# A change to a kernel

A Trainium2 kernel in Tile for eight cores. Each change is traced through the code before it is run; then its result is given, and at the end why.

## The inputs

From the reference program:

~~~python
kernel_name = 'mk_adaln_d1_jaxref_r4_0bc225'
~~~

The reference program's inputs, by name, type and shape, before any split over the cores:

~~~text
L0_attn_x: bfloat16 [8, 2048, 256]
L0_attn_w_qkv: bfloat16 [256, 1536]
L0_attn_b_qkv: bfloat16 [1536]
L0_attn_w_fc: bfloat16 [512, 256]
L0_attn_b_fc: bfloat16 [256]
L0_attn_gamma: bfloat16 [256]
L0_attn_beta: bfloat16 [256]
L0_ffn_W_r: bfloat16 [256, 256]
L0_ffn_W_k: bfloat16 [256, 256]
L0_ffn_W_v: bfloat16 [256, 256]
L0_ffn_mu_r: bfloat16 [256]
L0_ffn_mu_k: bfloat16 [256]
L0_c: bfloat16 [8, 256]
L0_wmod: bfloat16 [256, 1536]
~~~

## The kernel

This version passes the check below.

~~~python
import concourse.bass as bass
from concourse import mybir
from concourse.libnrt import PhysicalAddress, get_dma_mask_from_physical, logical_to_physical_core_id
BF = mybir.dt.bfloat16
F32 = mybir.dt.float32
A = mybir.ActivationFunctionType
O = mybir.AluOpType
AX = mybir.AxisListType
ET = mybir.EngineType
ALL = ("core_a", "core_b", "hbm")
NP = 8
NARM = 512
DL = 0.25
def input_shard_spec():
    return {"L0_attn_x": (ALL, None, None), "L0_c": (ALL, None)}
def kernel(tc, ins, outs):
    nc = tc.nc
    V, S, G, PE = nc.vector, nc.scalar, nc.gpsimd, nc.tensor
    out = outs[0]
    x = ins["L0_attn_x"]
    xv = x[0].rearrange("(b j p) d -> b p j d", p=128, j=2)
    xq = x[0].rearrange("(q j p) d -> q p j d", p=128, j=4)
    ov = out.rearrange("b (u j p) d -> u p b j d", p=128, j=2)
    with tc.sbuf_pool(name="cst", bufs=1) as cst, tc.sbuf_pool(name="wk", bufs=3) as wk, \
            tc.sbuf_pool(name="wk6", bufs=6) as wk6, \
            tc.psum_pool(name="ps", bufs=1) as ps:
        def C(shape, dt, name):
            return cst.tile(shape, dt, name=name)
        def P(shape, dt, name, tag, bufs):
            return ps.tile(shape, dt, name=name, tag=tag, bufs=bufs)
        X = [C([128, 4, 256], BF, f"X{q}") for q in range(4)]
        XH = [C([128, 2, 258], BF, f"XH{b}") for b in range(8)]
        XB = [C([128, 2, 256], BF, f"XB{b}") for b in range(8)]
        XT = [C([128, 2, 512], BF, f"XT{q}") for q in range(4)]
        H = [C([128, 2, 2 + 256], BF, f"H{u}") for u in range(NP)]
        every = [C([128, 7, 2, 256], BF, f"ev{u}") for u in range(NP)]
        mine = [C([128, 2, 256], BF, f"mine{u}") for u in range(NP)]
        row = lambda n: ins[n].rearrange("(o n) -> o n", o=1)
        nc.sync.dma_start(out=X[0][:, 0:2], in_=xv[0])
        nc.sync.dma_start(out=X[0][:, 2:4], in_=xv[1])
        for q in range(1, 4):
            nc.sync.dma_start(out=X[q][:], in_=xq[q])
        crow = C([1, 256], BF, "crow")
        S.dma_start(out=crow[:], in_=ins["L0_c"][:, :])
        brow = C([1, 1536], BF, "brow")
        S.dma_start(out=brow[:], in_=row("L0_attn_b_qkv"))
        bfc = C([1, 256], BF, "bfc")
        S.dma_start(out=bfc[:], in_=row("L0_attn_b_fc"))
        wm = ins["L0_wmod"].rearrange("(k p) n -> p k n", p=128)
        wmA = C([128, 2, 512], BF, "wmA")
        nc.sync.dma_start(out=wmA[:], in_=wm[:, :, 0:512])
        wmB = C([128, 2, 1024], BF, "wmB")
        nc.sync.dma_start(out=wmB[:], in_=wm[:, :, 512:1536])
        wqkv = C([128, 2, 1536], BF, "wqkv")
        nc.sync.dma_start(out=wqkv[:], in_=ins["L0_attn_w_qkv"].rearrange("(k p) n -> p k n", p=128))
        wfc = C([128, 4, 256], BF, "wfc")
        nc.sync.dma_start(out=wfc[:], in_=ins["L0_attn_w_fc"].rearrange("(k p) n -> p k n", p=128))
        gbb = C([128, 2, 256], BF, "gbb")
        for i, n in enumerate(("L0_attn_gamma", "L0_attn_beta")):
            nc.sync.dma_start(out=gbb[:, i, :], in_=row(n).broadcast_to([128, 256]))
        mu_rows = C([1, 2, 256], BF, "mu_rows")
        nc.sync.dma_start(out=mu_rows[:, 0, :], in_=row("L0_ffn_mu_r"))
        nc.sync.dma_start(out=mu_rows[:, 1, :], in_=row("L0_ffn_mu_k"))
        wf = []
        for n in ("W_r", "W_k", "W_v"):
            t = C([128, 2, 256], BF, n)
            nc.sync.dma_start(out=t[:], in_=ins[f"L0_ffn_{n}"].rearrange("(k p) n -> p k n", p=128))
            wf.append(t)
        man = tc.manual_schedule(engines={ET.PE, ET.Activation, ET.DVE, ET.Pool})
        man.__enter__()
        ones = C([128, 512], BF, "ones")
        V.memset(ones[:], 1.0)
        hcol = C([128, 4], BF, "hcol")
        V.memset(hcol[:, 0:1], 0.5)
        V.memset(hcol[:, 1:2], -1.0 / 256)
        V.memset(hcol[:, 2:3], 1.0 / (256 * DL))
        mhalf = C([128, 2], F32, "mhalf")
        V.memset(mhalf[:], -0.5)
        for b in range(8):
            V.memset(XH[b][:, :, 256:258], 1.0)
        V.memset(H[0][:, :, 0:2], 0.0)
        ident = C([128, 128], BF, "ident")
        G.memset(ident[:], 0.0)
        G.affine_select(out=ident[:], in_=ident[:], pattern=[[-1, 128]], compare_op=O.not_equal,
                        fill=1.0, base=0, channel_multiplier=1)
        bqb, bkb = C([33, 512], BF, "bqb"), C([33, 512], BF, "bkb")
        G.memset(bqb[:], 0.0)
        G.memset(bkb[:], 0.0)
        ab = C([128, 4, 128], BF, "ab")
        V.memset(ab[:], 0.0)
        jrow = C([128, 2], F32, "jrow")
        S.activation(jrow[:], mhalf[:], A.Tanh)
        def fill(n, tag="pt"):
            w = P([128, 512], F32, "fill", tag, 2)
            for _ in range(n):
                PE.matmul(w[:], ones[:, 0:128], ones[:], start=True, stop=True)
        gp = [P([128, 512], F32, f"g{k}", "pa", 2) for k in range(2)]
        sts = [C([128, 2, 6], F32, f"st{b}") for b in range(8)]
        mvs = [C([128, 2, 2], F32, f"mv{b}") for b in range(8)]
        ves = [C([128, 2], F32, f"ve{b}") for b in range(8)]
        nms = [C([128, 2], F32, f"nm{b}") for b in range(8)]
        rss = [C([128, 2], F32, f"rs{b}") for b in range(8)]
        nbs = [C([128, 2], F32, f"nb{b}") for b in range(8)]
        def xt(t):
            return X[t // 4][:, t % 4, :]
        def bn(t):
            V.bn_stats(sts[t // 2][:, t % 2, :], xt(t))
        def ag(b):
            for j in range(2):
                V.bn_aggr(mvs[b][:, j, :], sts[b][:, j, :])
        def vn(b):
            V.tensor_scalar(ves[b][:], mvs[b][:, :, 1], 1e-5, None, O.add)
            V.tensor_scalar(nms[b][:], mvs[b][:, :, 0], -1.0, None, O.mult)
            G.tensor_tensor(rss[b][:], ves[b][:], mhalf[:], O.pow)
            if b != 6:
                G.tensor_tensor(nbs[b][:], nms[b][:], rss[b][:], O.mult)
        def apply_act(t):
            b, j = t // 2, t % 2
            S.activation(XH[b][:, j, 0:256], xt(t), A.Identity, bias=nbs[b][:, j:j + 1], scale=rss[b][:, j:j + 1])
        def apply_dve(t):
            b, j = t // 2, t % 2
            V.tensor_scalar(XH[b][:, j, 0:256], xt(t), mvs[b][:, j, 0:1], rss[b][:, j:j + 1], O.subtract, O.mult)
        def gram(t):
            b, j = t // 2, t % 2
            for k in range(2):
                PE.matmul(gp[k][:, k * 128:257], XH[b][:, j, k * 128:(k + 1) * 128], XH[b][:, j, k * 128:257], start=t == 0, stop=t == 15)
        def xtr(q, tag="pt"):
            r = []
            for k in range(2):
                tp = P([128, 512], BF, "tpx", tag, 2)
                for j in range(4):
                    PE.transpose(tp[:, j * 128:(j + 1) * 128], XH[2 * q + j // 2][:, j % 2, k * 128:(k + 1) * 128], ident[:])
                r.append(tp)
            return r
        def xev(q, r, eng):
            for k in range(2):
                if eng[k] == "a":
                    S.activation(XT[q][:, k, :], r[k][:], A.Copy, bias=DL)
                else:
                    V.tensor_scalar(XT[q][:, k, :], r[k][:], DL, None, O.add)
        fill(9)
        ccol = P([128, 2], F32, "ccol", "pv", 1)
        for k in range(2):
            PE.matmul(ccol[:, k:k + 1], crow[:, k * 128:(k + 1) * 128], hcol[0:1, 0:1], start=True, stop=True)
        fill(1)
        th = C([128, 2], F32, "thc")
        sl = C([128, 2], F32, "sl")
        shl = C([128, 2, 4], BF, "shl")
        mc = C([128, 4], F32, "mc")
        ca1 = C([128, 2], F32, "ca1")
        sahl = C([128, 2, 4], BF, "sahl")
        uc = C([128, 2], F32, "uc")
        E = C([128, 2, 256], BF, "E")
        krow = C([1, 256], BF, "krow")
        V.memset(krow[:], 1.0 / (256 * DL))
        S.activation(th[:], ccol[:], A.Tanh)
        bn(0)
        bn(1)
        ag(0)
        bn(2)
        vn(0)
        bn(3)
        ag(1)
        apply_act(0)
        apply_act(1)
        bn(4)
        vn(1)
        bn(5)
        V.scalar_tensor_tensor(sl[:], th[:], 1.0, ccol[:], O.add, O.mult)
        ag(2)
        V.tensor_copy(shl[:, :, 0], sl[:])
        bn(6)
        V.tensor_tensor(shl[:, :, 1], sl[:], shl[:, :, 0], O.subtract)
        V.tensor_scalar(shl[:, :, 2], shl[:, :, 0], -DL, None, O.mult)
        vn(2)
        bn(7)
        ag(3)
        for t in range(2, 6):
            apply_act(t)
        bqf, bkf = C([1, 512], F32, "bqf"), C([1, 512], F32, "bkf")
        bps = [P([128, 512], F32, nm, "pk", 2) for nm in ("bq", "bk")]
        gz = P([128, 2, 256], F32, "gz", "pr", 1)
        gram(0)
        fill(1)
        gram(1)
        fill(1)
        gram(2)
        fill(1)
        PE.matmul(bps[0][:], ones[0:1, 0:128], brow[:, 0:512], start=True, stop=False)
        gram(3)
        PE.matmul(bps[1][:], ones[0:1, 0:128], brow[:, 512:1024], start=True, stop=False)
        mcp = P([128, 4, 2], F32, "mcp", "pv", 1)
        for a in range(4):
            for k in range(2):
                PE.matmul(mcp[:, a, :], wmA[:, k, a * 128:(a + 1) * 128], shl[:, k, 0:2], start=k == 0, stop=k == 1)
        bn(8)
        vn(3)
        bn(9)
        ag(4)
        V.tensor_reduce(mc[:], mcp[:], AX.X, O.add)
        bn(10)
        vn(4)
        V.tensor_scalar(ca1[:], mc[:, 2:4], 1.0, None, O.add)
        V.tensor_copy(sahl[:, :, 0], mc[:, 0:2])
        bn(11)
        ag(5)
        V.tensor_tensor(sahl[:, :, 1], mc[:, 0:2], sahl[:, :, 0], O.subtract)
        V.scalar_tensor_tensor(uc[:], ca1[:], -DL, mc[:, 0:2], O.mult, O.add)
        V.tensor_scalar(uc[:], uc[:], 1.0 / (256 * DL), None, O.mult)
        V.tensor_scalar(E[:, 0, :], ones[:, 0:256], uc[:, 0:1], None, O.mult)
        bn(12)
        vn(5)
        bn(13)
        ag(6)
        wkp, wqd = C([128, 2, 512], BF, "wkp"), C([128, 2, 512], BF, "wqd")
        def wscale(dst, off, k):
            V.tensor_scalar(dst[:, k, :], wqkv[:, k, off:off + 512], ca1[:, k:k + 1], None, O.mult)
        V.tensor_scalar(E[:, 1, :], ones[:, 0:256], uc[:, 1:2], None, O.mult)
        bn(14)
        vn(6)
        bn(15)
        ag(7)
        vn(7)
        gabs, gsg = C([128, 2, 256], F32, "gabs"), C([128, 2, 256], F32, "gsg")
        g2 = C([128, 2, 256], F32, "g2")
        wfm = C([128, 4], F32, "wfm")
        jk4 = C([128, 256], BF, "jk4")
        wfcc = C([128, 4, 256], BF, "wfcc")
        def wmean(p):
            V.tensor_scalar(jk4[:], wfc[:, p, :], 1.0 / 256, 0.0, O.mult, O.add, accum_out=wfm[:, p:p + 1])
        def gate(i):
            V.scalar_tensor_tensor(g2[:, i, :], gabs[:, i, :], 0.5, gsg[:, i, :], O.max, O.mult)
        wscale(wkp, 512, 0)
        apply_dve(12)
        apply_dve(13)
        wscale(wkp, 512, 1)
        apply_dve(15)
        work = []
        for i, o in ((0, 0), (1, 768)):
            for n in range(4):
                k, h = n // 2, n % 2
                work.append(lambda i=i, o=o, n=n, k=k, h=h: PE.matmul(gz[:, i, :], shl[:, k, h:h + 1].broadcast_to([128, 128]),
                                                                     wmB[:, k, o:o + 256], start=n == 0, stop=n == 3))
        for w, off in ((0, 0), (1, 512)):
            for k in range(2):
                for h in range(2):
                    work.append(lambda w=w, off=off, k=k, h=h: PE.matmul(bps[w][:], sahl[:, k, h:h + 1].broadcast_to([128, 128]),
                                                                        wqkv[:, k, off:off + 512], start=False, stop=k == 1 and h == 1))
        for t in range(4, 8):
            if t > 5:
                apply_act(t)
            gram(t)
            for _ in range(2):
                work.pop(0)()
        for t in range(8, 12):
            apply_act(t)
        S.activation(gabs[:], gz[:], A.Abs, scale=2.0)
        apply_act(14)
        V.tensor_scalar(gsg[:], gz[:], 0.0, 0.5, O.is_ge, O.subtract)
        gate(0)
        for t in range(8, 16):
            gram(t)
            work.pop(0)()
        S.activation(bqb[32:33, :], bps[0][32:33, :], A.Copy)
        fill(1)
        gs = C([128, 2, 258], BF, "gs")
        V.tensor_copy(gs[:, 0, 0:257], gp[0][:, 0:257])
        S.activation(gs[:, 1, 128:257], gp[1][:, 128:257], A.Copy)
        S.activation(bkb[0:1, :], bps[1][0:1, :], A.Copy)
        S.activation(bqf[:], bps[0][0:1, :], A.Copy)
        tb = P([128, 128], BF, "tb", "pt", 2)
        PE.transpose(tb[:], gs[:, 0, 128:256], ident[:])
        wmean(0)
        V.tensor_copy(gs[:, 1, 0:128], tb[:])
        wscale(wqd, 0, 0)
        wscale(wqd, 0, 1)
        wmean(1)
        tsb = C([128, 2, 512], BF, "tsb")
        tz = {}
        for m in (1, 0):
            t = tz[m] = P([128, 512], F32, "tz", "pt", 2)
            for k in range(2):
                PE.matmul(t[:], gs[:, k, m * 128:(m + 1) * 128], wkp[:, k, :], start=k == 0, stop=k == 1)
        rws = []
        for w in (wqd, wkp):
            rw = P([128, 512], F32, "rw", "pa", 2)
            for k in range(2):
                PE.matmul(rw[:], gs[:, k, 256:257].broadcast_to([128, 128]), w[:, k, :], start=k == 0, stop=k == 1)
            rws.append(rw)
        S.activation(tsb[:, 1, :], tz[1][:], A.Copy)
        V.tensor_copy(tsb[:, 0, :], tz[0][:])
        S.activation(bkf[:], bps[1][0:1, :], A.Copy, scale=2048.0)
        V.tensor_copy(bqb[0:1, :], rws[0][0:1, :])
        S.activation(bkb[32:33, :], rws[1][32:33, :], A.Copy)
        for k in range(2):
            V.scalar_tensor_tensor(E[:, k, k * 128:(k + 1) * 128], ident[:], ca1[:, k:k + 1],
                                   E[:, k, k * 128:(k + 1) * 128], O.mult, O.add)
        wmean(2)
        wmean(3)
        gg, gbeta = C([128, 256], BF, "gg"), C([128, 256], BF, "gbeta")
        G.tensor_tensor(gbeta[:], gbb[:, 1, :], g2[:, 0, :], O.mult)
        G.tensor_tensor(gg[:], gbb[:, 0, :], g2[:, 0, :], O.mult)
        def xb(b):
            for j in range(2):
                G.tensor_tensor(XB[b][:, j, :], xt(2 * b + j), gbeta[:], O.add)
        xb(0)
        xb(1)
        for p in range(4):
            G.tensor_scalar(wfcc[:, p, :], wfc[:, p, :], wfm[:, p:p + 1], None, O.subtract)
        xb(2)
        xb(3)
        rr = P([128, 512], F32, "rr", "pr", 1)
        for _ in range(2):
            PE.matmul(rr[:], ones[:, 0:128], ones[:], start=True, stop=True)
        scp = P([128, 4, 64], F32, "scp", "pv", 1)
        hs = [(p, h, slice(p * 128 + h * 64, p * 128 + h * 64 + 64), scp[h * 64:h * 64 + 64, p, :]) for p in range(4) for h in range(2)]
        for p, h, c, o in hs:
            for k in range(2):
                PE.matmul(o, wqd[:, k, c], tsb[:, k, c], start=p == 0 and k == 0, stop=False)
        for p, h, c, o in hs:
            PE.matmul(o, bqb[:, c], bkb[:, c], start=False, stop=False)
        for p, h, c, o in hs:
            PE.matmul(o, bqf[:, c], bkf[:, c], start=False, stop=p == 3)
        tv = []
        for h2 in range(2):
            t = P([128, 2, 256], F32, "tv", "pt", 2)
            for i in range(2):
                c = slice(1024 + (2 * h2 + i) * 128, 1024 + (2 * h2 + i + 1) * 128)
                for k in range(2):
                    PE.matmul(t[:, i, :], wqkv[:, k, c], E[:, k, :], start=k == 0, stop=False)
                PE.matmul(t[:, i, :], brow[:, c], krow[:], start=False, stop=True)
            tv.append(t)
        PE.matmul(rr[:, 0:256], ones[0:1, 0:128], bfc[:], start=True, stop=False)
        for k in range(2):
            PE.matmul(rr[:, 0:256], shl[:, k, 0:1].broadcast_to([128, 128]), wmA[:, k, 0:256], start=False, stop=False)
            PE.matmul(rr[:, 0:256], shl[:, k, 2:3].broadcast_to([128, 128]), wmA[:, k, 256:512], start=False, stop=k == 1)
        r0 = xtr(0, "pk")
        fill(1, "pa")
        mq = C([128, 4], F32, "mq")
        cb1 = C([128, 2], F32, "cb1")
        mu, mu1 = C([128, 4], F32, "mu"), C([128, 4], F32, "mu1")
        wrc, wrp = C([128, 2, 256], BF, "wrc"), C([128, 2, 256], BF, "wrp")
        wkc, wkpv = C([128, 2, 256], BF, "wkc"), C([128, 2, 256], BF, "wkpv")
        wvf = C([128, 2, 256], BF, "wvf")
        def ffn_t(a, tag, bufs):
            t = P([128, 2, 256], BF, "tpf", tag, bufs)
            for k in range(2):
                for m in range(2):
                    PE.transpose(t[:, k, m * 128:(m + 1) * 128], wf[a][:, m, k * 128:(k + 1) * 128], ident[:])
            return t
        mx, ex = C([128, 4], F32, "mx"), C([128, 4, 64], F32, "ex")
        sm, rec = C([128, 4], F32, "sm"), C([128, 4], F32, "rec")
        V.tensor_reduce(mx[:], scp[:], AX.X, O.max)
        V.tensor_tensor(ex[:], scp[:], mx[:].unsqueeze(2).broadcast_to([128, 4, 64]), O.subtract)
        S.activation(ex[:], ex[:], A.Exp, scale=0.125)
        wvt = C([128, 4, 256], BF, "wvt")
        for h2 in range(2):
            S.activation(wvt[:, 2 * h2:2 * h2 + 2, :], tv[h2][:], A.Copy)
        V.tensor_reduce(sm[:], ex[:], AX.X, O.add)
        V.reciprocal(rec[:], sm[:])
        for h in range(2):
            r = slice(h * 64, h * 64 + 64)
            V.tensor_tensor(ab[r, :, r], ex[r], rec[r].unsqueeze(2).broadcast_to([64, 4, 64]), O.mult)
        rsum, rneg = C([128, 1], F32, "rsum"), C([128, 2], F32, "rneg")
        rrs = C([128, 256], F32, "rrs")
        S.activation(rrs[:], rr[:, 0:256], A.Copy, scale=1.0 / (256 * DL), accum_out=rsum[:])
        xev(0, r0, "aa")
        dic = C([128, 2, 256], F32, "dic")
        vts = C([128, 4, 256], BF, "vts")
        vps = []
        for h2 in range(2):
            vp = P([128, 2, 256], F32, "vp", "pa", 2)
            for i in range(2):
                PE.matmul(vp[:, i, :], ab[:, 2 * h2 + i, :], wvt[:, 2 * h2 + i, :], start=True, stop=True)
            vps.append(vp)
        V.tensor_scalar(rneg[:], ca1[:], rsum[:], -1.0 / 256, O.add, O.mult)
        V.tensor_scalar(dic[:, 0, :], rrs[:], rneg[:, 0:1], None, O.add)
        V.tensor_copy(vts[:, 0:2, :], vps[0][:])
        S.activation(vts[:, 2:4, :], vps[1][:], A.Copy)
        V.tensor_scalar(dic[:, 1, :], rrs[:], rneg[:, 1:2], None, O.add)
        for k in range(2):
            V.scalar_tensor_tensor(dic[:, k, k * 128:(k + 1) * 128], ident[:], ca1[:, k:k + 1],
                                   dic[:, k, k * 128:(k + 1) * 128], O.mult, O.add)
        msb = C([128, 2, 256], BF, "msb")
        mps = []
        for k in range(2):
            mp = P([128, 256], F32, "mp", "pk", 2)
            for p in range(4):
                PE.matmul(mp[:], vts[:, p, k * 128:(k + 1) * 128], wfcc[:, p, :], start=p == 0, stop=p == 3)
            mps.append(mp)
        for k in range(2):
            V.tensor_tensor(msb[:, k, :], mps[k][:], dic[:, k, :], O.add)
        sb_c = mq[:, 0:2]
        def ffn_pe():
            mcq = P([128, 16], F32, "mcq", "pv", 1)
            for a in range(4):
                for k in range(2):
                    PE.matmul(mcq[:, 2 * a:2 * a + 2], wmB[:, k, 256 + a * 128:256 + (a + 1) * 128], shl[:, k, 0:2], start=k == 0, stop=k == 1)
            for a in range(2):
                for k in range(2):
                    c = 8 + 2 * a + k
                    PE.matmul(mcq[:, c:c + 1], mu_rows[:, a, k * 128:(k + 1) * 128], ones[0:1, 0:1], start=True, stop=True)
            return mcq, ffn_t(1, "pk", 2), ffn_t(0, "pk", 2), ffn_t(2, "pr", 1)
        def ffn_small(mcq):
            V.tensor_reduce(mq[:], mcq[:, 0:8].rearrange("p (a b) -> p a b", b=2), AX.X, O.add)
            V.tensor_copy(mu[:], mcq[:, 8:12])
            V.tensor_scalar(mu1[:], mcq[:, 8:12], -1.0, 1.0, O.mult, O.add)
            V.tensor_scalar(cb1[:], mq[:, 2:4], 1.0, None, O.add)
        def ffn_w(a, t, wc, wp):
            for k in range(2):
                S.activation(wc[:, k, :], t[:, k, :], A.Copy, scale=mu[:, 2 * a + k:2 * a + k + 1])
            for k in range(2):
                V.tensor_scalar(wp[:, k, :], t[:, k, :], mu1[:, 2 * a + k:2 * a + k + 1], None, O.mult)
        def ffn_v(t):
            gate(1)
            for k in range(2):
                V.scalar_tensor_tensor(wvf[:, k, :], t[:, k, :], 0.5, g2[:, 1, :], O.mult, O.mult)
        x1s, pks, prs, kas, ths, pys, r1s, mv2s, r2s, sss, v1s, sts2 = ({} for _ in range(12))
        v2s, nm2s, nb2s, n2s, pts, krs, pvs, pds = ({} for _ in range(8))
        def stA_pe(u):
            q, j0 = u // 2, 2 * (u % 2)
            py = pys[u] = P([128, 2, 256], F32, "py", "pa", 2)
            for i in range(2):
                for k in range(2):
                    PE.matmul(py[:, i, :], XT[q][:, k, (j0 + i) * 128:(j0 + i + 1) * 128], msb[:, k, :], start=k == 0, stop=k == 1)
        def stA_sq(u):
            ss = sss[u] = wk.tile([128, 2], F32, name="ss")
            jk = wk.tile([128, 256], BF, name="jk")
            for i in range(2):
                S.activation(jk[:], pys[u][:, i, :], A.Square, scale=1.0 / 16, accum_out=ss[:, i:i + 1])
        def stA_eps(u):
            v1 = v1s[u] = wk.tile([128, 2], F32, name="v1")
            V.tensor_scalar(v1[:], sss.pop(u)[:], 1e-6, None, O.add)
        def stA_pow(u):
            r1 = r1s[u] = wk.tile([128, 2], F32, name="r1")
            G.tensor_tensor(r1[:], v1s.pop(u)[:], mhalf[:], O.pow)
        def stB_1(u):
            py, r1 = pys.pop(u), r1s.pop(u)
            t1 = wk.tile([128, 2, 256], BF, name="t1")
            x1 = x1s[u] = wk6.tile([128, 2, 256], BF, name="x1")
            st = sts2[u] = wk.tile([128, 2, 6], F32, name="st2")
            for i in range(2):
                V.scalar_tensor_tensor(t1[:, i, :], py[:, i, :], r1[:, i:i + 1], gg[:], O.mult, O.mult)
            for i in range(2):
                V.tensor_tensor(x1[:, i, :], t1[:, i, :], XB[u][:, i, :], O.add)
        def stB_2(u):
            for i in range(2):
                V.bn_stats(sts2[u][:, i, :], x1s[u][:, i, :])
        def stB_ag(u, i):
            if i == 0:
                mv2s[u] = wk.tile([128, 2, 2], F32, name="mv2")
            V.bn_aggr(mv2s[u][:, i, :], sts2[u][:, i, :])
        def stB_v(u):
            mv = mv2s[u]
            v2 = v2s[u] = wk.tile([128, 2], F32, name="v2")
            nm = nm2s[u] = wk.tile([128, 1], F32, name="nm2")
            V.tensor_scalar(v2[:], mv[:, :, 1], 1e-5, None, O.add)
            V.tensor_scalar(nm[:], mv[:, 1, 0:1], -1.0, None, O.mult)
        def stB_pow(u):
            r2 = r2s[u] = wk.tile([128, 2], F32, name="r2")
            nb = nb2s[u] = wk.tile([128, 1], F32, name="nb2")
            G.tensor_tensor(r2[:], v2s.pop(u)[:], mhalf[:], O.pow)
            G.tensor_tensor(nb[:], nm2s.pop(u)[:], r2[:, 1:2], O.mult)
        def stC_n2(u):
            n2 = n2s[u] = wk.tile([128, 2, 256], BF, name="n2")
            mv, r2, nb, x1 = mv2s.pop(u), r2s.pop(u), nb2s.pop(u), x1s[u]
            return (lambda: V.tensor_scalar(n2[:, 0, :], x1[:, 0, :], mv[:, 0, 0:1], r2[:, 0:1], O.subtract, O.mult),
                    lambda: S.activation(n2[:, 1, :], x1[:, 1, :], A.Identity, bias=nb[:], scale=r2[:, 1:2]))
        def stC_tr(u):
            n2 = n2s.pop(u)
            pt = pts[u] = P([128, 2, 256], BF, "pth", "pt", 2)
            for i in range(2):
                for k in range(2):
                    PE.transpose(pt[:, k, i * 128:(i + 1) * 128], n2[:, i, k * 128:(k + 1) * 128], ident[:])
        def stC_h(u):
            pt = pts.pop(u)
            if u >= NP - 2:
                V.tensor_scalar(H[u][:, 1, 2:258], pt[:, 1, :], cb1[:, 1:2], sb_c[:, 1:2], O.mult, O.add)
            for k in range(1 if u >= NP - 2 else 2):
                S.activation(H[u][:, k, 2:258], pt[:, k, :], A.Identity, bias=sb_c[:, k:k + 1], scale=cb1[:, k:k + 1])
        def stC_carry(u):
            if u + 1 < NP:
                G.tensor_copy(H[u + 1][:, :, 1:2], H[u][:, :, 257:258])
        def stD_k(u):
            pk = pks[u] = P([128, 2, 256], F32, "pk", "pk", 2)
            for d in range(2):
                n = 0
                for k in range(2):
                    for w, sh in ((wkc, 0), (wkpv, 1)):
                        PE.matmul(pk[:, d, :], w[:, k, d * 128:(d + 1) * 128], H[u][:, k, 2 - sh:258 - sh], start=n == 0, stop=n == 3)
                        n += 1
        def stD_relu(u):
            kr = krs[u] = wk.tile([128, 2, 256], BF, name="kr")
            S.activation(kr[:], pks.pop(u)[:], A.Relu)
        def stD_sq(u):
            kr = krs.pop(u)
            ka = kas[u] = wk.tile([128, 2, 256], BF, name="ka")
            (V if u >= NP - 2 else G).tensor_tensor(ka[:], kr[:], kr[:], O.mult)
        def stD_r(u):
            pr = prs[u] = P([128, 2, 256], F32, "pr", "pr", 1)
            for i in range(2):
                n = 0
                for k in range(2):
                    for w, sh in ((wrc, 0), (wrp, 1)):
                        a = 2 + i * 128 - sh
                        PE.matmul(pr[:, i, :], H[u][:, k, a:a + 128], w[:, k, :], start=n == 0, stop=n == 3)
                        n += 1
        def stD_tanh(u):
            th = ths[u] = wk.tile([128, 2, 256], BF, name="th")
            S.activation(th[:], prs.pop(u)[:], A.Tanh, scale=0.5)
        def stE_pe(u):
            ka = kas.pop(u)
            pv = pvs[u] = P([128, 2, 256], F32, "pv", "pv", 1)
            for i in range(2):
                for k in range(2):
                    PE.matmul(pv[:, i, :], ka[:, k, i * 128:(i + 1) * 128], wvf[:, k, :], start=k == 0, stop=k == 1)
        def stE_pd(u):
            pd = pds[u] = wk.tile([128, 2, 256], BF, name="pd")
            V.scalar_tensor_tensor(pd[:], ths.pop(u)[:], 1.0, pvs.pop(u)[:], O.add, O.mult)
        def stE_out(u):
            V.tensor_tensor(mine[u][:], pds.pop(u)[:], x1s.pop(u)[:], O.add)
        with tc.collective(replica_groups=[list(range(8))], shared_outs=[t[:] for t in every], sems=NP,
                           alternate_barrier_sems=True) as cc:
            def send(u):
                for arm in tc.SwitchCoreId([ET.Pool, ET.SP], n=NARM):
                    r = arm.logical % 8
                    if r == 0:
                        cc.wait_entry_barrier(synchronizes=[every[u][:]])
                        cc.wait_inc(cc.sems[u], 3 * 16 + 4 * 8, acquire=[every[u][:]])
                        nc.sync.dma_start(out=ov[u][:, 0], in_=mine[u][:])
                        for i in range(2):
                            nc.sync.dma_start(out=ov[u][:, 1:8, i], in_=every[u][:, :, i])
                    else:
                        root = logical_to_physical_core_id(arm.logical - r, arm.node_id_4, trn_type="TRN2")
                        pa = PhysicalAddress.from_phys(root, node_id=arm.node_id_4)
                        mask = get_dma_mask_from_physical(arm.pa.phys, root)
                        cc.remote_dma(every[u][:, r - 1], mine[u][:], remote_sem=cc.sems[u], pid=pa.pnc,
                                      routing_id=pa.rid, dma_engine_mask=mask)
            on = lambda u: 0 <= u < NP
            on = lambda u: 0 <= u < NP
            for i in range(NP + 3):
                a, b, c, d, e = i, i - 1, i - 2, i - 3, i - 4
                late = d >= NP - 2
                if on(c):
                    n2d, n2a = stC_n2(c)
                if on(a):
                    stA_pe(a)
                    stA_sq(a)
                if on(b):
                    stB_1(b)
                if on(c):
                    n2d()
                    n2a()
                if on(b):
                    stB_2(b)
                    stB_ag(b, 0)
                if on(d):
                    stD_k(d)
                    stD_relu(d)
                if on(a):
                    stA_eps(a)
                    stA_pow(a)
                if on(b):
                    stB_ag(b, 1)
                if on(d):
                    stD_sq(d)
                if on(e):
                    stE_pe(e)
                    stE_pd(e)
                if on(b):
                    stB_v(b)
                    stB_pow(b)
                if on(c):
                    stC_tr(c)
                    stC_h(c)
                    stC_carry(c)
                if on(e):
                    stE_out(e)
                    send(e)
                if on(d):
                    stD_r(d)
                    stD_tanh(d)
                if d == NP - 1:
                    stE_pe(d)
                    stE_pd(d)
                    stE_out(d)
                    send(d)
                if i < 3:
                    xev(i + 1, xtr(i + 1), "aa")
                if i == 0:
                    mcq, tk, tr_, tv_ = ffn_pe()
                    ffn_small(mcq)
                if i == 1:
                    ffn_w(1, tk, wkc, wkpv)
                if i == 2:
                    ffn_w(0, tr_, wrc, wrp)
                    ffn_v(tv_)
                if 4 <= i + 4 < NP:
                    xb(i + 4)
        man.__exit__(None, None, None)
~~~

## The check

Each version is built for the chip and then run in the instruction-level simulator with its race detector on. The run must end, and the outputs must be finite and agree with the reference within bounds. A version can fail by a data race, a semaphore race, a deadlock, NaN or inf, wrong values, a read of memory that it has not written, or a refusal by the build. The simulator fills memory that was never written with NaN and refuses most reads of bytes that still belong to an earlier tile. Tile gives a tile its slot at its first write; tiles of one tag take their slots in the order in which the code first writes them, while other ready work may be reordered; a deadlock over slots is found when the kernel is built.

## Change 1, to the kernel above

~~~diff
--- before.py
+++ after.py
@@ -275,6 +275,9 @@
         wscale(wqd, 0, 0)
         wscale(wqd, 0, 1)
         wmean(1)
+        for k in range(1):
+            V.scalar_tensor_tensor(E[:, k, k * 128:(k + 1) * 128], ident[:], ca1[:, k:k + 1],
+                                   E[:, k, k * 128:(k + 1) * 128], O.mult, O.add)
         tsb = C([128, 2, 512], BF, "tsb")
         tz = {}
         for m in (1, 0):
@@ -292,11 +295,10 @@
         S.activation(bkf[:], bps[1][0:1, :], A.Copy, scale=2048.0)
         V.tensor_copy(bqb[0:1, :], rws[0][0:1, :])
         S.activation(bkb[32:33, :], rws[1][32:33, :], A.Copy)
-        for k in range(2):
+        for k in range(1, 2):
             V.scalar_tensor_tensor(E[:, k, k * 128:(k + 1) * 128], ident[:], ca1[:, k:k + 1],
                                    E[:, k, k * 128:(k + 1) * 128], O.mult, O.add)
         wmean(2)
-        wmean(3)
         gg, gbeta = C([128, 256], BF, "gg"), C([128, 256], BF, "gbeta")
         G.tensor_tensor(gbeta[:], gbb[:, 1, :], g2[:, 0, :], O.mult)
         G.tensor_tensor(gg[:], gbb[:, 0, :], g2[:, 0, :], O.mult)
@@ -309,18 +311,15 @@
             G.tensor_scalar(wfcc[:, p, :], wfc[:, p, :], wfm[:, p:p + 1], None, O.subtract)
         xb(2)
         xb(3)
-        rr = P([128, 512], F32, "rr", "pr", 1)
-        for _ in range(2):
-            PE.matmul(rr[:], ones[:, 0:128], ones[:], start=True, stop=True)
         scp = P([128, 4, 64], F32, "scp", "pv", 1)
         hs = [(p, h, slice(p * 128 + h * 64, p * 128 + h * 64 + 64), scp[h * 64:h * 64 + 64, p, :]) for p in range(4) for h in range(2)]
         for p, h, c, o in hs:
-            for k in range(2):
-                PE.matmul(o, wqd[:, k, c], tsb[:, k, c], start=p == 0 and k == 0, stop=False)
+            PE.matmul(o, bqf[:, c], bkf[:, c], start=p == 0, stop=False)
         for p, h, c, o in hs:
-            PE.matmul(o, bqb[:, c], bkb[:, c], start=False, stop=False)
+            for k in range(2):
+                PE.matmul(o, wqd[:, k, c], tsb[:, k, c], start=False, stop=False)
         for p, h, c, o in hs:
-            PE.matmul(o, bqf[:, c], bkf[:, c], start=False, stop=p == 3)
+            PE.matmul(o, bqb[:, c], bkb[:, c], start=False, stop=p == 3)
         tv = []
         for h2 in range(2):
             t = P([128, 2, 256], F32, "tv", "pt", 2)
@@ -330,12 +329,12 @@
                     PE.matmul(t[:, i, :], wqkv[:, k, c], E[:, k, :], start=k == 0, stop=False)
                 PE.matmul(t[:, i, :], brow[:, c], krow[:], start=False, stop=True)
             tv.append(t)
+        rr = P([128, 512], F32, "rr", "pr", 1)
         PE.matmul(rr[:, 0:256], ones[0:1, 0:128], bfc[:], start=True, stop=False)
         for k in range(2):
             PE.matmul(rr[:, 0:256], shl[:, k, 0:1].broadcast_to([128, 128]), wmA[:, k, 0:256], start=False, stop=False)
             PE.matmul(rr[:, 0:256], shl[:, k, 2:3].broadcast_to([128, 128]), wmA[:, k, 256:512], start=False, stop=k == 1)
         r0 = xtr(0, "pk")
-        fill(1, "pa")
         mq = C([128, 4], F32, "mq")
         cb1 = C([128, 2], F32, "cb1")
         mu, mu1 = C([128, 4], F32, "mu"), C([128, 4], F32, "mu1")
@@ -353,6 +352,8 @@
         V.tensor_reduce(mx[:], scp[:], AX.X, O.max)
         V.tensor_tensor(ex[:], scp[:], mx[:].unsqueeze(2).broadcast_to([128, 4, 64]), O.subtract)
         S.activation(ex[:], ex[:], A.Exp, scale=0.125)
+        wmean(3)
+        gate(1)
         wvt = C([128, 4, 256], BF, "wvt")
         for h2 in range(2):
             S.activation(wvt[:, 2 * h2:2 * h2 + 2, :], tv[h2][:], A.Copy)
@@ -409,10 +410,10 @@
         def ffn_w(a, t, wc, wp):
             for k in range(2):
                 S.activation(wc[:, k, :], t[:, k, :], A.Copy, scale=mu[:, 2 * a + k:2 * a + k + 1])
+        def ffn_wv(a, t, wc, wp):
             for k in range(2):
                 V.tensor_scalar(wp[:, k, :], t[:, k, :], mu1[:, 2 * a + k:2 * a + k + 1], None, O.mult)
         def ffn_v(t):
-            gate(1)
             for k in range(2):
                 V.scalar_tensor_tensor(wvf[:, k, :], t[:, k, :], 0.5, g2[:, 1, :], O.mult, O.mult)
         x1s, pks, prs, kas, ths, pys, r1s, mv2s, r2s, sss, v1s, sts2 = ({} for _ in range(12))
@@ -537,12 +538,11 @@
                         cc.remote_dma(every[u][:, r - 1], mine[u][:], remote_sem=cc.sems[u], pid=pa.pnc,
                                       routing_id=pa.rid, dma_engine_mask=mask)
             on = lambda u: 0 <= u < NP
-            on = lambda u: 0 <= u < NP
             for i in range(NP + 3):
                 a, b, c, d, e = i, i - 1, i - 2, i - 3, i - 4
-                late = d >= NP - 2
                 if on(c):
                     n2d, n2a = stC_n2(c)
+                    n2a()
                 if on(a):
                     stA_pe(a)
                     stA_sq(a)
@@ -550,7 +550,6 @@
                     stB_1(b)
                 if on(c):
                     n2d()
-                    n2a()
                 if on(b):
                     stB_2(b)
                     stB_ag(b, 0)
@@ -562,7 +561,9 @@
                     stA_pow(a)
                 if on(b):
                     stB_ag(b, 1)
-                if on(d):
+                if on(c):
+                    stC_tr(c)
+                if d >= NP - 2:
                     stD_sq(d)
                 if on(e):
                     stE_pe(e)
@@ -571,8 +572,10 @@
                     stB_v(b)
                     stB_pow(b)
                 if on(c):
-                    stC_tr(c)
                     stC_h(c)
+                if 0 <= d < NP - 2:
+                    stD_sq(d)
+                if on(c):
                     stC_carry(c)
                 if on(e):
                     stE_out(e)
@@ -585,16 +588,22 @@
                     stE_pd(d)
                     stE_out(d)
                     send(d)
-                if i < 3:
-                    xev(i + 1, xtr(i + 1), "aa")
                 if i == 0:
                     mcq, tk, tr_, tv_ = ffn_pe()
                     ffn_small(mcq)
+                    ffn_wv(1, tk, wkc, wkpv)
+                    ffn_w(1, tk, wkc, wkpv)
                 if i == 1:
-                    ffn_w(1, tk, wkc, wkpv)
+                    xev(1, xtr(1), "aa")
+                    fill(2)
+                    ffn_wv(0, tr_, wrc, wrp)
+                    ffn_w(0, tr_, wrc, wrp)
                 if i == 2:
-                    ffn_w(0, tr_, wrc, wrp)
                     ffn_v(tv_)
+                    xev(2, xtr(2), "aa")
+                    fill(3)
+                if i == 4:
+                    xev(3, xtr(3), "aa")
                 if 4 <= i + 4 < NP:
                     xb(i + 4)
         man.__exit__(None, None, None)
~~~

### Trace

1. The hunks in the diff's order.
 - E: the `k=0` diagonal update moves up to just after `wmean(1)`. `k=1` stays. `wmean(3)` is removed from its place after `wmean(2)`.
 - Scores: `rr` and its two warm-up matmuls are removed. The three groups into `scp` (tag `pv`) are reordered to bqf/bkf, wqd/tsb, bqb/bkb, with `start` and `stop` moved.
 - `rr` (tag `pr`) is now created just before the bfc matmul. `fill(1, "pa")` is removed.
 - `wmean(3)` and `gate(1)` are inserted after the Exp.
 - `ffn_w` is split into `ffn_w` (ACT) and `ffn_wv` (DVE). `gate(1)` leaves `ffn_v`.
 - Loop: `n2a` is issued earlier, `stC_tr` is earlier, and `stD_sq` is split by `d`. A duplicate `on` and `late` are dropped.
 - Loop tail: `xtr`/`xev` of q=1, 2, 3 now fall at i=1, 2, 4. `fill(2)` and `fill(3)` (tag `pt`) are added. The ffn steps move one trip earlier for `tk` and `tr_`.

2. E update. `E[:, 0, :]` is first written by `V.tensor_scalar(E[:, 0, :], ones[:, 0:256], uc[:, 0:1], ...)`, long before. `ca1` and `ident` also exist by then. The only reader, `wqkv[:, k, c], E[:, k, :]`, stays later. Both accesses of slice 0 are on DVE, with tile dependencies tracked. Nothing is left open here.

3. `wmean(3)`: who reads `wfm[:, 3:4]`, and where? The definition is `V.tensor_scalar(jk4[:], wfc[:, p, :], 1.0 / 256, 0.0, O.mult, O.add, accum_out=wfm[:, p:p + 1])`, and it is the only writer of `wfm`. The reader is
 `for p in range(4): G.tensor_scalar(wfcc[:, p, :], wfc[:, p, :], wfm[:, p:p + 1], None, O.subtract)`.
 This loop is unchanged context, placed between `xb(1)` and `xb(2)`. The order in code after the change is: `wmean(0)` and `wmean(1)` before tsb, `wmean(2)` after the E update, the Pool loop p=0..3, the scores, tv, rr, r0, mx, ex, Exp, and only then `wmean(3)`.
 Trips: p=0 reads column 0, written. p=1 reads column 1, written. p=2 reads column 2, written just before. p=3 reads column 3, which nothing has written at that point.

4. Could the later write still reach the p=3 read? Dependencies follow the trace order of accesses, so a read before a write becomes write-after-read: `wmean(3)` waits for the Pool instruction, not the reverse. No schedule can put the write first. Could another tile have left numbers there? `wfm = C([128, 4], F32, "wfm")` is in `cst`, `bufs=1`, with its own name and no other writer. Column 3 is therefore never-written SBUF, which the simulator holds as NaN. This happens on all schedules.

5. Does the value matter? `wfcc[:, 3, :]` is the p=3 moving operand in `PE.matmul(mp[:], vts[:, p, ...], wfcc[:, p, :], ..., stop=p == 3)`. It enters `mps`, then `msb`, then every `py`, so it would spoil all outputs. The unwritten read is the earlier event.

6. Score reorder. For p=0, `start=p == 0` fires for h=0 (partitions 0–63) and h=1 (64–127), different quadrants, so neither clears the other. The Trainium skill's PSUM page states that `first_mm` clears the bank's bits over the quadrants written and that a later write to a clear column overwrites. So p=1..3 begin with overwrites in disjoint 64-column slices, then accumulate. The last group bqb/bkb has `stop=p == 3`. The sums are the same three terms. `bqf` and `bkf` are written by ACT above this point. This reorder is sound.

7. `rr` and `pr`. The bfc matmul has `start=True` over `0:256`, and `rrs` reads only `0:256`, so losing the 512-wide warm-up leaves nothing unread. The previous holder `gz` has its readers `gabs` and `gsg` well earlier. Without `fill(1, "pa")`, `vps` takes the two `pa` slots after `rws`, whose readers (the bqb and bkb copies) come earlier.

8. `gate(1)` early. `gabs` and `gsg` cover both i slices, since `gz[:, 1, :]` is finished before `S.activation(gabs...)` (work items 4..7 are popped at t=6 and 7). `g2[:, 1, :]` is written before `ffn_v`. Legal.

9. ffn split. At i=0, `ffn_small` writes `mu`, `mu1` and `cb1`. Then `ffn_wv(1)` reads `tk` on DVE and `ffn_w(1)` reads it on ACT; Tile serialises two engines on one bank. At i=1, `tr_` follows likewise. Both `pk` slots are free before `stD_k(0)` at i=3. `tv_` in `pr` is read at i=2, before `stD_r(0)` at i=3. `wkpv` and `wrp` are written before their first use.

10. XT timing and `pt`. `stA_pe(2)` at i=2 needs XT[1], written at i=1. `stA_pe(4)` at i=4 needs XT[2], written at i=2. `stA_pe(6)` at i=6 needs XT[3], written at i=4. At i=1 two `tpx` tiles fill both `pt` slots; the fill waits on `xev(1)`, whose ACT predecessors need only earlier work. At i=2 `pth(0)` is drained by `stC_h(0)`, issued before `xev(2)`. No circle.

11. Loop moves. `n2a` for c needs `r2` and `nb2` from the previous trip's `stB_pow`. `stC_tr` still follows both `n2d` and `n2a`. At i=5 (d=2), `stD_sq(2)` on Pool still precedes `stE_pe(2)` at i=6. At i=9 and i=10 (d=6 and 7), the DVE version precedes `stE_pe` in the same trip for d=7. The `wk` ring of 3 covers these lifetimes.

12. Weighing. Every other move closes. The Pool read of `wfm[:, 3:4]` ahead of its only writer is certain on any schedule, and no line before it writes those bytes. It is ordered by a write-after-read edge, so it is not a race. NaN in `wfcc`, `msb` and the outputs would be its consequence only if the read went through. The forecast is a read of never-written memory, with NaN as the other way the same fault could be named.

Verdict before the run: it reads memory that it has not written, or goes out of bounds (chance of passing: 3 in 100).

### Result

The version read memory that it had not written, or went out of bounds.

~~~text
concourse.bass_interp.WorkerFailure: Worker process crashed during simulation: 1 (exit code 1), 2 (exit code 1), 3 (exit code 1), 4 (exit code 1), 5 (exit code 1), 6 (exit code 1), 7 (exit code 1), 8 (exit code 1)
Worker 1 raised RuntimeError: Attempt to read data for sbuf tensor wfm_409 (id: 137) accessed memory that's uninitialized
(The other workers' errors are in this exception's `raised`, and on stderr.)
~~~

## Trying a fix

Steps 3 and 4 found this fault: the uninitialized sbuf tensor `wfm_409` (id 137) is `wfm`, whose column 3 is unwritten. The repair must put `wmean(3)` before its Pool reader. Moving only the p=3 subtraction behind it keeps the deferral of `wmean(3)`.

~~~diff
--- before.py
+++ after.py
@@ -308,5 +308,5 @@
         xb(0)
         xb(1)
-        for p in range(4):
+        for p in range(3):
             G.tensor_scalar(wfcc[:, p, :], wfc[:, p, :], wfm[:, p:p + 1], None, O.subtract)
         xb(2)
@@ -354,4 +354,5 @@
         S.activation(ex[:], ex[:], A.Exp, scale=0.125)
         wmean(3)
+        G.tensor_scalar(wfcc[:, 3, :], wfc[:, 3, :], wfm[:, 3:4], None, O.subtract)
         gate(1)
         wvt = C([128, 4, 256], BF, "wvt")
~~~

Column 3 of `wfm` is now written on DVE before Pool reads it, and `wfcc[:, 3, :]` is still written before the `mp` matmuls. The new chain from the score matmuls through DVE and Pool to `mp` only points forward, so it closes no circle. No tile is added. The remaining risk is a second fault in the reordered scores or loop that the early crash hid; the slot orders there look consistent. Chance of passing: 91 in 100.

The patched version passed the check.

The run confirms that the patched version passes the check in the simulator; it was not run on a chip. The patch cures the fault: the p=3 subtraction now has its writer before it. It keeps `wmean(3)` deferred and gives up only the early place of that one subtraction on Pool, now behind `xb(2)` and `xb(3)`. Putting `wmean(3)` back after `wmean(2)` would also mend it, but would undo that line of the change.

## Why change 1 failed

Dependencies follow the order in which the code records accesses, so a write recorded after a read waits for that read, and no schedule can reverse them. The rule comes from how Tile tracks accesses. Before the change all four `wmean` calls stood ahead of the Pool loop, and that protected every column.

A chip would be harmed too: it would take whatever column 3 held as the mean of `wfc[:, 3, :]`, which reaches every output through `wfcc`, `mps` and `msb` (not run).

The trace in hindsight. The forecast was right, by the right cause. Steps 3 and 4 decided it, and they hold. The patched version keeps the score reorder, the ffn split and the loop moves, which settles those doubts in the simulator only, and for all of them together.

To carry over. When a change moves a write that fills one column of a small tile, find every reader of that column and check that it still comes later in the code, loops over all columns on another engine included.
